# A change to a kernel

A Trainium2 kernel in raw Bass. Each change is traced through the code before it is run; then its result is given, and at the end why.

## The inputs

From the reference program:

~~~python
kernel_name = 'mk_conv_preact_d2_conv_nchw256_0340c3'
~~~

The reference program's inputs, by name, type and shape:

~~~text
x: float32 [8, 256, 128, 128]
L0_conv_w1: float32 [64, 256]
L0_conv_b1: float32 [64]
L0_conv_wd: float32 [64, 1, 3, 3]
L0_conv_bd: float32 [64]
L0_conv_w2: float32 [144, 64]
L0_conv_b2: float32 [144]
L1_conv_Wq: float32 [256, 256]
L1_conv_bq: float32 [256]
L1_conv_Wk: float32 [256, 256]
L1_conv_bk: float32 [256]
L1_conv_Wv: float32 [256, 256]
L1_conv_bv: float32 [256]
~~~

## The kernel

This version passes the check below. Parts that the changes do not touch are left out, as marked.

~~~python
from contextlib import ExitStack
import concourse.bass as bass
from concourse import mybir
F32 = mybir.dt.float32
BF16 = mybir.dt.bfloat16
FP16 = mybir.dt.float16
I32 = mybir.dt.int32
ALU = mybir.AluOpType
ACT = mybir.ActivationFunctionType
P = 128
IMAGES, CH, ROWS, COLS = 8, 256, 128, 128
HALVES = CH // P
PIX = ROWS * COLS
TAPS = 9
KW = 3
GROUPS = 16
GC = CH // GROUPS
CR = 64
NW = TAPS * GROUPS
BR = 4
NB = ROWS // BR
TAIL = 3
LOADS = ((NB - TAIL + 1) // 2, (NB - TAIL) // 2)
BP = BR * COLS
PADW = COLS + 2
RING = 8
ROWT = KW * CH
FILLS = BR * HALVES // 4
PAIRS = ROWS // 2
HEADS = 8
GN_EPS = 1e-5
KSUM_EPS = 1e-6
EXPONENT = 0x7F800000
TINY = 1e-30
W_RANGE = 512.0
BIAS_ROWS = 96
PARTS = 3
DEN_COLS = 32
def two_block_kernel(nc, x, w1t, b1, wd, bd, w2t, b2, wk, bk, wqv_in, bq, bv, ident_in, gmean_in, headmask_in, densel_in, partsel_in, headsel_in, out):
    x_v = x.rearrange("b (h p) r c -> b p h (r c)", p=P)
    out_v = out.rearrange("b (h p) r c -> b p h (r c)", p=P)
    with ExitStack() as ctx:
        def sb(name, shape, dt=F32):
            return ctx.enter_context(nc.sbuf_tensor(name, shape, dt))
        def sem(name):
            return ctx.enter_context(nc.semaphore(name))
        X = sb("X", [P, HALVES, PIX])
        w1_s = sb("w1_s", [P, HALVES, P])
        b1_s = sb("b1_s", [P, 1])
        wd_s = sb("wd_s", [P, TAPS])
        wdiag = sb("wdiag", [P, 2, KW, P])
        zero_row = sb("zero_row", [P, PADW])
        bd_s = sb("bd_s", [P, 1])
# ... lines 54 to 80 left out
        w_last = sb("w_last", [P, 2, GROUPS])
        y = sb("y", [P, 2, KW, PADW])
        y_last = sb("y_last", [CR, COLS])
        y2 = sb("y2", [P, 2, 2, COLS])
        place = sb("place", [P, 2 * KW * CH])
        sums = place[:, :].rearrange("p (s k c) -> p s k c", s=2, k=KW)
        wqv = place[:, 0:HALVES * 2 * CH].rearrange("p (h m) -> p h m", h=HALVES)
        arena = sb("arena", [P, RING * ROWT + 2 * TAPS * CH])
        xt = arena[:, 0:RING * ROWT]
        ring = xt.rearrange("p (r k c) -> p r k c", r=RING, k=KW)
        prod = arena[:, RING * ROWT:].rearrange("p (s k c) -> p s k c", s=2, k=TAPS)
        at = [0]
        def piece(n):
            at[0] += n
            return arena[:, at[0] - n:at[0]]
# ... lines 96 to 98 left out
        XO = CH + 1
# ... lines 100 to 108 left out
        part_rest = piece(CH)[0:1, :]
        part_mid = piece(CH)[0:1, :].bitcast(BF16)[:, 0:CH]
        fold_end = at[0]
        at[0] = RING * ROWT + 2 * TAPS * CH - HALVES * (P + DEN_COLS) - BR * HALVES * P // 2
        fold_start = at[0]
        assert fold_end <= fold_start
        kv_w = piece(HALVES * P).rearrange("p (h n) -> p h n", h=HALVES)
        den_w = piece(HALVES * DEN_COLS).rearrange("p (h n) -> p h n", h=HALVES)
        headsel = piece(BR * HALVES * P // 2).bitcast(BF16).rearrange("p (c h n) -> p c h n", c=BR, h=HALVES)
        assert at[0] <= RING * ROWT + 2 * TAPS * CH
        at[0] = 0
        q_act = piece(2 * HALVES * BP).rearrange("p (s h n) -> p s h n", s=2, h=HALVES)
        q_sb = piece(2 * HALVES * BP).rearrange("p (s h n) -> p s h n", s=2, h=HALVES)
        rden_wide = piece(HALVES * BP).rearrange("p (h n) -> p h n", h=HALVES)
        ratio = piece(HALVES * BP).rearrange("p (h n) -> p h n", h=HALVES)
        rden = piece(P)
        rden_rest = piece(P)
        rden_high = piece(P // 2).bitcast(BF16)
        rden_parts = piece(P // 2).bitcast(BF16)
        tail = piece(TAIL * HALVES * BP).rearrange("p (t h n) -> p t h n", t=TAIL, h=HALVES)
        assert at[0] <= fold_start
        ksum_eps = sb("ksum_eps", [P, HALVES])
        w_max = sb("w_max", [P, 1])
        w_pow = sb("w_pow", [1, 2])
        ps = ctx.enter_context(nc.psum_tensor("ps", [P, 8, 512], F32))
        XT_BANK, W_BANK, INV_BANK = 0, 4, 6
        Y_BANK, Y2_BANK = 3, 3
        KZ_BANK, KT_BANK, KX_BANK = 0, 2, 4
        QZ_BANK, NUM_BANK, DEN_BANK, WIDE_BANK = 0, 4, 6, (7, 6)
        GN_BANK, SHIFT_BANK = 2, 6
        FOLD_BANK = 6
        const_loaded = sem("const_loaded")
        sel_loaded = sem("sel_loaded")
        w_loaded = sem("w_loaded")
        x_loaded = [sem("x_loaded0"), sem("x_loaded1")]
        tail_loaded = sem("tail_loaded")
        x_placed = sem("x_placed")
        out_stored = [sem("out_stored0"), sem("out_stored1")]
        init_done = sem("init_done")
        gn_in = sem("gn_in")
        gn_mm = sem("gn_mm")
        gn_root = sem("gn_root")
        gn_ready = sem("gn_ready")
        xn_ready = sem("xn_ready")
        y_mm = sem("y_mm")
        y_halo = sem("y_halo")
        y_evac = sem("y_evac")
        y2_mm = sem("y2_mm")
        y2_evac = sem("y2_evac")
        xt_mm = sem("xt_mm")
        xt_evac = sem("xt_evac")
        ring_clear = sem("ring_clear")
        w_ready = sem("w_ready")
        w_last_ready = sem("w_last_ready")
        last_made = sem("last_made")
        mult_two = sem("mult_two")
        mult_done = sem("mult_done")
        sum_two = sem("sum_two")
        sum_done = sem("sum_done")
        last_used = sem("last_used")
        inv_ready = sem("inv_ready")
        x1_done = sem("x1_done")
        w_max_in = sem("w_max_in")
        w_max_mm = sem("w_max_mm")
        w_scaled = sem("w_scaled")
        shift_mm = sem("shift_mm")
        bias_ready = sem("bias_ready")
        xs_ready = sem("xs_ready")
        kz_mm = sem("kz_mm")
        kt_mm = sem("kt_mm")
        kl_ready = sem("kl_ready")
        kt_evac = sem("kt_evac")
        k_ready = sem("k_ready")
        kx_done = sem("kx_done")
        fold_in = sem("fold_in")
        fold_mm = sem("fold_mm")
        qz_mm = sem("qz_mm")
        ql_ready = sem("ql_ready")
        qz_read = sem("qz_read")
        q_relu_ready = sem("q_relu_ready")
        q_ready = sem("q_ready")
        den_mm = sem("den_mm")
        rden_ready = sem("rden_ready")
        num_mm = sem("num_mm")
        wide_mm = sem("wide_mm")
        wide_evac = sem("wide_evac")
        num_read = sem("num_read")
        out_ready = sem("out_ready")
        N_CONST = 15
        block = ctx.enter_context(nc.Block())
        def images(eng, image):
            with eng.Fori(0, IMAGES - 1) as i:
                image(i, False)
            image(IMAGES - 1, True)
        def block_steps(eng, step):
            for s in range(-2, 2):
                step(s, s % 2)
            with eng.Fori(1, NB // 2 - 2) as j:
                step(2 * j, 0)
                step(2 * j + 1, 1)
            for s in range(NB - 4, NB):
                step(s, s % 2)
        def ahead(s, n):
            return not isinstance(s, int) or 0 <= s + n < NB
        def first(s, n):
            return isinstance(s, int) and s < n
        @block.sync
        def _(sp):
            for dst, src in ((w1_s[:, :, :], w1t.rearrange("(h p) n -> p h n", p=P)), (b1_s[:, :], b1), (wd_s[:, :], wd),
                             (bd_s[:, :], bd), (w2_s[:, :], w2t), (b2_row[:, :], b2),
                             (bq_s[:, :], bq), (bv_row[:, :], bv), (wk_raw, wk.rearrange("(h p) n -> p h n", p=P)), (bk_row, bk),
                             (ident[:, :], ident_in), (gmean[:, :], gmean_in), (headmask[:, :], headmask_in),
                             (densel[:, :, :], densel_in), (partsel[:, :], partsel_in)):
                sp.dma_start(dst, src).then_inc(const_loaded, 16)
            def load(i, t, par):
                sp.dma_start(X[:, :, bass.ds(t * BP, BP)], x_v[i, :, :, bass.ds(t * BP, BP)]).then_inc(x_loaded[par], 16)
            load(0, 0, 0)
            load(0, 1, 1)
            with sp.Fori(1, LOADS[1]) as j:
                sp.wait_ge(x_loaded[0], 16 * j)
                load(0, 2 * j, 0)
                sp.wait_ge(x_loaded[1], 16 * j)
                load(0, 2 * j + 1, 1)
            sp.wait_ge(x_loaded[0], 16 * LOADS[1])
            load(0, NB - TAIL - 1, 0)
            for t in range(NB - TAIL, NB):
                sp.dma_start(X[:, :, bass.ds(t * BP, BP)], x_v[0, :, :, bass.ds(t * BP, BP)]).then_inc(x_placed, 16)
            def image(i, last):
                def store(t, par):
                    sp.wait_ge(out_ready, NB * i + t + 1)
                    sp.dma_start(out_v[i, :, :, bass.ds(t * BP, BP)], X[:, :, bass.ds(t * BP, BP)]).then_inc(out_stored[par], 16)
                def next_load(t_half, par):
                    if not last:
                        sp.wait_ge(out_stored[par], 16 * (NB // 2 * i + t_half + 1))
                        sp.wait_ge(x_loaded[par], 16 * (LOADS[par] * (i + 1) + t_half))
                        load(i + 1, 2 * t_half + par, par)
                sp.wait_ge(x1_done, PAIRS * (i + 1))
                sp.dma_start(wqv, wqv_in.rearrange("(h p) n -> p h n", p=P)).then_inc(w_loaded, 16)
                sp.wait_ge(gn_ready, 2 * i + 2)
                sp.dma_start(headsel, headsel_in).then_inc(sel_loaded, 16)
                store(0, 0)
                store(1, 1)
                next_load(0, 0)
                with sp.Fori(1, LOADS[1]) as j:
                    store(2 * j, 0)
                    next_load(j - 1, 1)
                    store(2 * j + 1, 1)
                    next_load(j, 0)
                store(NB - TAIL - 1, 0)
                next_load(LOADS[1] - 1, 1)
                store(NB - TAIL, 1)
                next_load(LOADS[0] - 1, 0)
                def place_tail(t):
                    if not last:
                        sp.wait_ge(out_stored[t % 2], 16 * (NB // 2 * i + t // 2 + 1))
                        sp.dma_start(X[:, :, t * BP:(t + 1) * BP], tail[:, t - (NB - TAIL), :, :]).then_inc(x_placed, 16)
                store(NB - 2, 0)
                if not last:
                    sp.wait_ge(tail_loaded, 16 * TAIL * (i + 1))
                place_tail(NB - 3)
                store(NB - 1, 1)
                place_tail(NB - 2)
                place_tail(NB - 1)
            images(sp, image)
            for par in range(2):
                sp.wait_ge(out_stored[par], 16 * (NB // 2) * IMAGES)
        @block.gpsimd
        def _(pool):
            def image(i, last):
                def add_products(s, par, r):
                    row = BR * s + r
                    pool.wait_ge(mult_two, ROWS * i + row + 1)
                    if not (first(s, 1) and r < 2):
                        pool.wait_ge(inv_ready, ROWS * i + row - 1)
                    nc.gpsimd.tensor_tensor(sums[:, r % 2, :, :], prod[:, r % 2, 0:KW, :], prod[:, r % 2, KW:2 * KW, :],
                                            ALU.add).then_inc(sum_two, 1)
                    pool.wait_ge(w_last_ready, ROWS * i + row + 1)
                    if not (first(s, 1) and r < 2):
                        pool.wait_ge(last_used, ROWS * i + row - 1)
                    if r % 2 == 1 and not (isinstance(s, int) and s == NB - 1 and r == BR - 1):
                        pool.wait_ge(xt_evac, FILLS * (NB * i + s) + r // 2 + 2)
                    if first(s, 1) and r == 0:
                        pool.wait_ge(xt_evac, FILLS * NB * i + 1)
                    slot = (BR * par + r + 1) % RING
                    nc.gpsimd.tensor_tensor(
                        prod[:, r % 2, TAPS - 1, :].rearrange("p (g c) -> p g c", c=GC),
                        w_last[:, r % 2, :].unsqueeze(2).to_broadcast([P, GROUPS, GC]),
                        ring[:, slot, KW - 1, :].rearrange("p (g c) -> p g c", c=GC), ALU.mult).then_inc(last_made, 1)
                    pool.wait_ge(mult_done, ROWS * i + row + 1)
                    pool.wait_ge(sum_two, ROWS * i + row + 1)
                    nc.gpsimd.tensor_tensor(sums[:, r % 2, 0, :], sums[:, r % 2, 0, :], prod[:, r % 2, 2 * KW, :],
                                            ALU.add).then_inc(sum_done, 1)
                def add_block(s, par):
                    for r in range(BR):
                        add_products(s, par, r)
                add_block(0, 0)
                add_block(1, 1)
                with pool.Fori(1, NB // 2 - 1) as j:
                    add_block(2 * j, 0)
                    add_block(2 * j + 1, 1)
                add_block(NB - 2, 0)
                add_block(NB - 1, 1)
                def add_output(t):
                    xa = X[:, :, bass.ds(t * BP, BP)]
                    pool.wait_ge(num_read, NB * i + t + 1)
                    nc.gpsimd.tensor_tensor(xa, ratio[:, :, :], xa, ALU.add).then_inc(out_ready, 1)
                def q_sum(t, par):
                    for h in range(HALVES):
                        pool.wait_ge(q_relu_ready, 2 * (NB * i + t) + h + 1)
                        pool.wait_ge(ql_ready, 2 * (NB * i + t) + h + 1)
                        nc.gpsimd.tensor_tensor(q_sb[:, par, h, :], q_sb[:, par, h, :], q_act[:, par, h, :],
                                                ALU.add).then_inc(q_ready, 1)
                q_sum(0, 0)
                q_sum(1, 1)
                with pool.Fori(1, NB // 2) as j:
                    add_output(2 * j - 2)
                    q_sum(2 * j, 0)
                    add_output(2 * j - 1)
                    q_sum(2 * j + 1, 1)
                add_output(NB - 2)
                add_output(NB - 1)
            images(pool, image)
        @block.scalar
        def _(act):
            def gn_guess(n):
                act.wait_ge(gn_in, 3 * n + 3)
                nc.scalar.activation(gn_ln[:, :], gn_var[:, :], ACT.Ln)
                act.drain()
                nc.scalar.activation(gn_r0[:, :], gn_ln[:, :], ACT.Exp, scale=-0.5).then_inc(gn_root, 1)
            def normalise(i, b, par):
                if not first(b, 2):
                    act.wait_ge(xt_mm, FILLS * (NB * i + b - 1))
                for h in range(HALVES):
                    ins = nc.scalar.activation(
                        xn[:, par, h, :, 1:1 + COLS],
                        X[:, h, bass.ds(b * BP, BP)].rearrange("p (r c) -> p r c", r=BR),
                        ACT.Identity, bias=gn_shift[:, h:h + 1], scale=gn_rstd[:, h:h + 1])
                ins.then_inc(xn_ready, 1)
            def y_out(i, b, par):
                act.wait_ge(y_mm, NB * i + b + 1)
                yp = ps[:, Y_BANK, 0:2 * COLS].rearrange("p (r c) -> p r c", r=2)
                def put(lo, dst, src):
                    return nc.scalar.activation(dst, src, ACT.Identity, bias=b1_s[lo:lo + CR, :])
                if first(b, 1):
                    nc.scalar.copy(y[0:CR, par, 0, :], zero_row[0:CR, :])
                else:
                    put(CR, y[CR:P, 1 - par, 2:3, 1:1 + COLS], yp[CR:P, 0:1, :]).then_inc(y_halo, 1)
                    nc.scalar.copy(y[0:CR, par, 0, 1:1 + COLS], y_last[:, :])
                put(CR, y[CR:P, par, 0:2, 1:1 + COLS], yp[CR:P, :, :])
                put(0, y[0:CR, par, 1:3, 1:1 + COLS], yp[0:CR, :, :])
                if not (isinstance(b, int) and b == 0):
                    act.drain()
                put(0, y_last[:, :], yp[0:CR, 1, :]).then_inc(y_evac, 1)
                if isinstance(b, int) and b == NB - 1:
                    nc.scalar.copy(y[CR:P, par, 2, :], zero_row[CR:P, :]).then_inc(y_halo, 1)
            def y2_out(i, b, par):
                act.wait_ge(y2_mm, NB * i + b + 1)
                nc.scalar.activation(y2[:, par, :, :], ps[:, Y2_BANK, 0:2 * COLS].rearrange("p (r c) -> p r c", r=2),
                                     ACT.Identity, bias=bd_s[:, :]).then_inc(y2_evac, 1)
            def xt_out(i, b, par, f):
                if not first(b, 2):
                    act.wait_ge(mult_done, ROWS * i + BR * b - 5 + 2 * f)
                if first(b, 1) and f == 0:
                    act.wait_ge(ring_clear, i + 1)
                act.wait_ge(xt_mm, FILLS * (NB * i + b) + f + 1)
                r = par * BR + 2 * f
                nc.scalar.copy(ring[:, r:r + 2, :, :].rearrange("p r k c -> p (r k c)"),
                               ps[:, XT_BANK:XT_BANK + 3, :].rearrange("p b n -> p (b n)")).then_inc(xt_evac, 1)
            def softplus_log(dst, z, scale=1.0, bias=0.0, z_read=None):
                ins = nc.scalar.activation(dst, z, ACT.Abs, scale=scale, bias=bias)
                if z_read is not None:
                    ins.then_inc(z_read, 1)
                act.drain()
                nc.scalar.activation(dst, dst, ACT.Exp, scale=-1.0)
                act.drain()
                return nc.scalar.activation(dst, dst, ACT.Ln, bias=1.0)
# ... lines 385 to 387 left out
            def image(i, last):
# ... lines 389 to 391 left out
                def step(s, par):
                    if isinstance(s, int) and s == 1:
                        act.wait_ge(x_placed, 16 * TAIL * (i + 1))
                    starts = isinstance(s, int) and s < 0
                    if ahead(s, 2):
                        y_out(i, s + 2, par)
                    if isinstance(s, int) and s == -2:
                        xt_out(i, 0, 0, 0)
                        xt_out(i, 0, 0, 1)
                    if ahead(s, 1):
# ... lines 402 to 404 left out
                        if not starts:
                            xt_out(i, s + 1, 1 - par, 1)
                    if ahead(s, 3) and not (isinstance(s, int) and s == -2):
                        normalise(i, s + 3, 1 - par)
                block_steps(act, step)
                gn_guess(2 * i + 1)
                def k_pair(u, par):
                    act.wait_ge(kz_mm, PAIRS * i + u + 1)
                    if not first(u, 2):
                        act.wait_ge(k_ready, PAIRS * i + u - 1)
                    softplus_log(k_act[:, par, :], ps[:, KZ_BANK + par, :], k_unscale[:, 1:2]).then_inc(kl_ready, 1)
                    act.wait_ge(kt_mm, PAIRS * i + u + 1)
                    if not first(u, 2):
                        act.wait_ge(kx_done, PAIRS * i + u - 1)
                    nc.scalar.copy(xt_sb[:, par, :, 0:CH], ps[:, KT_BANK + par, :].rearrange("p (t m) -> p t m", t=2)
                                   ).then_inc(kt_evac, 1)
# ... lines 421 to 425 left out
                def q_log(t, par):
                    for h in range(HALVES):
                        act.wait_ge(qz_mm, 2 * (NB * i + t) + h + 1)
                        softplus_log(q_act[:, par, h, :], ps[:, QZ_BANK + 2 * par + h, :],
                                     bias=q_bias[:, h:h + 1], z_read=qz_read).then_inc(ql_ready, 1)
                def wide_out(t):
                    for h in range(HALVES):
                        act.wait_ge(wide_mm, 2 * (NB * i + t) + h + 1)
                        if h == 0 and not first(t, 1):
                            act.wait_ge(num_read, NB * i + t)
                        nc.scalar.copy(rden_wide[:, h, :], ps[:, WIDE_BANK[h], :]).then_inc(wide_evac, 1)
# ... lines 437 to 455 left out
        def _(dve):
            def stat(t):
                for h in range(HALVES):
                    nc.vector.bn_stats(stats[:, h, bass.ds(t, 1), :], X[:, h, bass.ds(t * BP, BP)])
            def stat_loaded(n, t, t_half, par):
                dve.wait_ge(x_loaded[par], 16 * (LOADS[par] * n + t_half + 1))
                stat(t)
            def groupnorm_start():
                dve.drain()
                for h in range(HALVES):
                    ins = nc.vector.bn_aggr(mean_var[:, h, :], stats[:, h, :, :].rearrange("p t s -> p (t s)"))
                ins.then_inc(gn_in, 1)
            def groupnorm_end(n, meanwhile=None):
# ... lines 469 to 477 left out
                nc.vector.scalar_tensor_tensor(gn_var[:, :], ps[:, GN_BANK, 4:6], GN_EPS, gn_avg[:, :],
                                               ALU.add, ALU.add).then_inc(gn_in, 1)
                if meanwhile is not None:
                    meanwhile()
# ... lines 482 to 485 left out
                dve.drain()
                nc.vector.tensor_scalar(gn_t[:, :], gn_t[:, :], -0.5, 1.5, ALU.mult, ALU.add)
                dve.drain()
                nc.vector.tensor_tensor(gn_rstd[:, :], gn_r0[:, :], gn_t[:, :], ALU.mult)
                dve.drain()
                nc.vector.tensor_scalar(gn_neg[:, :], gn_mean[:, :], -1.0, None, ALU.mult)
                nc.vector.scalar_tensor_tensor(gn_shift[:, :], gn_mean[:, :], -1.0, gn_rstd[:, :],
                                               ALU.mult, ALU.mult).then_inc(gn_ready, 1)
            def in_parts(parts, row, n):
                dve.drain()
                nc.vector.tensor_copy(parts[0:1, 0:n], row)
                dve.drain()
                nc.vector.tensor_tensor(part_rest[:, 0:n], row, parts[0:1, 0:n], ALU.subtract)
                dve.drain()
                nc.vector.tensor_copy(part_mid[:, 0:n], part_rest[:, 0:n])
                dve.drain()
                nc.vector.tensor_copy(parts[32:33, 0:n], part_mid[:, 0:n])
                nc.vector.tensor_tensor(part_rest[:, 0:n], part_rest[:, 0:n], part_mid[:, 0:n], ALU.subtract)
                dve.drain()
                return nc.vector.tensor_copy(parts[64:65, 0:n], part_rest[:, 0:n])
            nc.vector.memset(y[:, :, :, :], 0.0)
            nc.vector.memset(wdiag[:, :, :, :], 0.0)
            nc.vector.memset(b2_parts[:, :], 0.0)
            nc.vector.memset(k_parts[:, :], 0.0)
            nc.vector.memset(one_row, 1.0)
            nc.vector.memset(ones_bf[:, :], 1.0)
            nc.vector.memset(zero_row[:, :], 0.0)
            nc.vector.memset(xn[:, :, :, :, 0:1], 0.0)
            nc.vector.memset(xn[:, :, :, :, PADW - 1:PADW], 0.0)
            dve.wait_ge(const_loaded, 16 * N_CONST)
            dve.drain()
            for half in range(2):
                lane = slice(half * CR, (half + 1) * CR)
                for e in range(2):
                    for o in range(2):
                        kh = 2 * e + half - o
                        if not 0 <= kh < KW:
                            continue
                        for kw in range(KW):
                            nc.vector.tensor_scalar(wdiag[lane, e, kw, o * CR:(o + 1) * CR], ident[lane, lane],
                                                    wd_s[lane, kh * KW + kw:kh * KW + kw + 1], None, ALU.mult)
            in_parts(b2_parts, b2_row[:, :], NW).then_inc(init_done, 1)
            nc.vector.tensor_reduce(w_max[:, :], wk_raw.rearrange("p h m -> p (h m)"), mybir.AxisListType.X, ALU.max,
                                    apply_absolute_value=True).then_inc(w_max_in, 1)
            dve.wait_ge(w_max_mm, 1)
            nc.vector.tensor_reduce(w_pow[:, 0:1], ps[0:1, GN_BANK, 0:P], mybir.AxisListType.X, ALU.max)
            dve.drain()
            nc.vector.tensor_scalar(w_pow[:, 0:1], w_pow[:, 0:1], TINY, None, ALU.max)
            dve.drain()
            nc.vector.tensor_scalar(w_pow[:, 0:1].bitcast(I32), w_pow[:, 0:1].bitcast(I32), EXPONENT, None, ALU.bitwise_and)
            dve.drain()
            nc.vector.tensor_scalar(w_pow[:, 1:2], w_pow[:, 0:1], 1.0 / W_RANGE, None, ALU.mult)
            dve.drain()
            nc.vector.reciprocal(w_pow[:, 0:1], w_pow[:, 1:2]).then_inc(w_max_in, 1)
            dve.wait_ge(w_max_mm, 2)
            nc.vector.tensor_copy(k_unscale[:, :], ps[:, GN_BANK, 0:2])
            dve.drain()
            nc.vector.tensor_scalar(wk_raw, wk_raw, k_unscale[:, 0:1], None, ALU.mult)
            nc.vector.tensor_scalar(bk_row, bk_row, k_unscale[0:1, 0:1], None, ALU.mult)
            dve.drain()
            nc.vector.tensor_copy(wk_parts[:, 0, :, :], wk_raw)
            dve.drain()
            nc.vector.tensor_tensor(wk_parts[:, 1, :, :], wk_raw, wk_parts[:, 0, :, :], ALU.subtract)
            in_parts(k_parts, bk_row, CH)
            with dve.Fori(0, LOADS[1]) as j:
                stat_loaded(0, 2 * j, j, 0)
                stat_loaded(0, 2 * j + 1, j, 1)
            stat_loaded(0, NB - TAIL - 1, LOADS[0] - 1, 0)
            dve.wait_ge(x_placed, 16 * TAIL)
            for t in range(NB - TAIL, NB):
                stat(t)
            groupnorm_start()
            groupnorm_end(0)
            def image(i, last):
                def products(s, par, r):
                    row = BR * s + r
                    dve.wait_ge(w_ready, ROWS * i + row + 1)
                    if not (first(s, 1) and r < 2):
                        dve.wait_ge(sum_done, ROWS * i + row - 1)
                    nc.vector.tensor_copy(w_last[:, r % 2, :], ps[:, W_BANK + r % 2, NW - GROUPS:NW]).then_inc(w_last_ready, 1)
                    def multiply(lo, hi, slot):
                        kws = min(hi - lo, KW)
                        places = ring[:, slot:slot + (hi - lo + KW - 1) // KW, 0:kws, :]
                        return nc.vector.tensor_tensor(
                            prod[:, r % 2, lo:hi, :].rearrange("p k (g c) -> p (k g) c", c=GC),
                            ps[:, W_BANK + r % 2, GROUPS * lo:GROUPS * hi].unsqueeze(2).to_broadcast(
                                [P, GROUPS * (hi - lo), GC]),
                            places.rearrange("p r k (g c) -> p (r k g) c", c=GC), ALU.mult)
                    if first(s, 1) and r == 0:
                        dve.wait_ge(xt_evac, FILLS * NB * i + 1)
                    above = (BR * par + r - 1) % RING
                    if above == RING - 1:
                        multiply(0, KW, above)
                        multiply(KW, 2 * KW, 0).then_inc(mult_two, 1)
                    else:
                        multiply(0, 2 * KW, above).then_inc(mult_two, 1)
                    if r % 2 == 1 and not (isinstance(s, int) and s == NB - 1 and r == BR - 1):
                        dve.wait_ge(xt_evac, FILLS * (NB * i + s) + r // 2 + 2)
                    if not (first(s, 1) and r < 2):
                        dve.wait_ge(last_used, ROWS * i + row - 1)
                    multiply(2 * KW, TAPS - 1, (BR * par + r + 1) % RING).then_inc(mult_done, 1)
                def add_rows(s, pair):
                    q = 2 * s + pair
                    dve.wait_ge(inv_ready, ROWS * i + 2 * q + 2)
                    xa = X[:, :, bass.ds(q * 2 * COLS, 2 * COLS)]
                    nc.vector.tensor_tensor(xa, ps[:, INV_BANK + pair, :].rearrange("p (h n) -> p h n", h=2), xa,
                                            ALU.add).then_inc(x1_done, 1)
                def step(s, par):
                    if not ahead(s, 0):
                        return
                    products(s, par, 0)
                    products(s, par, 1)
                    if not first(s, 1):
                        add_rows(s - 1, 1)
                    products(s, par, 2)
                    if isinstance(s, int) and s == NB - 1:
                        nc.vector.memset(xt[:, 0:ROWT], 0.0)
                        dve.drain()
                    products(s, par, 3)
                    if not first(s, 1):
                        dve.wait_ge(x1_done, PAIRS * i + 2 * s)
                        stat(s - 1)
                    add_rows(s, 0)
                nc.vector.memset(ring[:, RING - 1, :, :], 0.0).then_inc(ring_clear, 1)
                dve.drain()
                dve.wait_ge(x_placed, 16 * TAIL * (i + 1))
                block_steps(dve, step)
                add_rows(NB - 1, 1)
                dve.drain()
                stat(NB - 1)
                groupnorm_start()
                groupnorm_end(2 * i + 1)
                nc.vector.memset(xt_sb[:, :, :, CH:XO], 1.0)
                def split_x(u, par):
                    if not first(u, 2):
                        dve.wait_ge(kt_mm, PAIRS * i + u - 1)
                    for h in range(HALVES):
                        nc.vector.tensor_scalar(xs[:, par, h, :], X[:, h, bass.ds(u * 2 * COLS, 2 * COLS)],
                                                gn_rstd[:, h:h + 1], gn_shift[:, h:h + 1], ALU.mult, ALU.add)
                    dve.drain()
                    nc.vector.tensor_copy(x_parts[:, par, 0, :, :], xs[:, par, :, :])
                    dve.drain()
                    nc.vector.tensor_tensor(x_parts[:, par, 1, :, :], xs[:, par, :, :], x_parts[:, par, 0, :, :],
                                            ALU.subtract).then_inc(xs_ready, 1)
                def k_sum(u, par):
                    dve.wait_ge(kl_ready, PAIRS * i + u + 1)
                    if not first(u, 2):
                        dve.wait_ge(kx_done, PAIRS * i + u - 1)
                    k = k_sb[:, par, :, :].rearrange("p t m -> p (t m)")
                    nc.vector.tensor_scalar(k, ps[:, KZ_BANK + par, :], k_unscale[:, 1:2], 0.0, ALU.mult, ALU.max)
                    dve.drain()
                    nc.vector.tensor_tensor(k, k, k_act[:, par, :], ALU.add).then_inc(k_ready, 1)
                dve.drain()
                split_x(0, 0)
# ... lines 640 to 645 left out
                dve.wait_ge(shift_mm, i + 1)
                nc.vector.tensor_tensor(q_bias[:, :], ps[:, SHIFT_BANK, 0:HALVES], bq_s[:, :], ALU.add).then_inc(bias_ready, 1)
                with dve.Fori(1, PAIRS // 2) as j:
                    split_x(2 * j, 0)
# ... lines 650 to 657 left out
                dve.drain()
                nc.vector.tensor_scalar(ksum_eps[:, :], kx_sb[:, :, CH], KSUM_EPS, None, ALU.add)
                dve.drain()
                for h in range(HALVES):
# ... lines 662 to 669 left out
                def q_relu(t, par):
                    for h in range(HALVES):
                        dve.wait_ge(qz_read, 2 * (NB * i + t) + h + 1)
                        nc.vector.tensor_scalar(q_sb[:, par, h, :], ps[:, QZ_BANK + 2 * par + h, :], q_bias[:, h:h + 1], 0.0,
                                                ALU.add, ALU.max).then_inc(q_relu_ready, 1)
                def reciprocals(t):
                    dve.wait_ge(den_mm, NB * i + t + 1)
                    nc.vector.reciprocal(rden, ps[:, DEN_BANK, 0:P])
                    dve.drain()
                    nc.vector.tensor_copy(rden_high, rden)
                    dve.drain()
                    nc.vector.scalar_tensor_tensor(rden_rest, rden_high, partsel[:, 0:1], rden, ALU.mult, ALU.add)
                    dve.drain()
                    nc.vector.tensor_copy(rden_high, rden_rest)
                    dve.drain()
                    nc.vector.scalar_tensor_tensor(rden_parts, rden_high, partsel[:, 1:2], rden_rest,
                                                   ALU.mult, ALU.add).then_inc(rden_ready, 1)
                def output(t):
                    dve.wait_ge(num_mm, NB * i + t + 1)
                    dve.wait_ge(wide_evac, 2 * (NB * i + t + 1))
                    if not first(t, 1):
                        dve.wait_ge(out_ready, NB * i + t)
                    nc.vector.tensor_tensor(ratio[:, :, :], ps[:, NUM_BANK:NUM_BANK + 2, :], rden_wide[:, :, :],
                                            ALU.mult).then_inc(num_read, 1)
                LAG = 4
# ... lines 695 to 729 left out
        def _(pe):
            mm = nc.tensor.matmul
            def groupnorm(n):
                pe.wait_ge(gn_in, 3 * n + 1)
                mm(ps[:, GN_BANK, 0:4], gmean[:, :], mean_var[:, :, :].rearrange("p h s -> p (h s)"),
                   start=True, stop=True).then_inc(gn_mm, 1)
                pe.wait_ge(gn_in, 3 * n + 2)
                mm(ps[:, GN_BANK, 4:6], gmean[:, :], gn_dev[:, :], start=True, stop=True).then_inc(gn_mm, 1)
            pe.wait_ge(init_done, 1)
            pe.wait_ge(w_max_in, 1)
            mm(ps[0:1, GN_BANK, 0:P], w_max[:, :], ident[:, :], start=True, stop=True).then_inc(w_max_mm, 1)
            pe.wait_ge(w_max_in, 2)
            mm(ps[:, GN_BANK, 0:2], one_row, w_pow[:, :], start=True, stop=True).then_inc(w_max_mm, 1)
            groupnorm(0)
            def image(i, last):
                def y_of(b, par):
                    pe.wait_ge(xn_ready, NB * i + b + 1)
                    if not first(b, 1):
                        pe.wait_ge(y_evac, NB * i + b)
                    if not first(b, 2):
                        pe.wait_ge(y2_evac, NB * i + b - 1)
                    for h in range(HALVES):
                        for half in range(2):
                            lane = slice(half * CR, (half + 1) * CR)
                            ins = mm(ps[lane, Y_BANK, 0:2 * COLS].rearrange("p (r c) -> p r c", r=2), w1_s[:, h, lane],
                                     xn[:, par, h, 1 - half::2, 1:1 + COLS], start=(h == 0), stop=(h == HALVES - 1))
                    ins.then_inc(y_mm, 1)
                def fill(b, par, f):
                    if not (first(b, 1) and f == 0):
                        pe.wait_ge(xt_evac, FILLS * (NB * i + b) + f)
                    for c in range(2 * KW * HALVES):
                        r, kw, h = 2 * f + c // (KW * HALVES), c // HALVES % KW, c % HALVES
                        ins = mm(ps[:, XT_BANK + c // 4, c % 4 * P:(c % 4 + 1) * P], xn[:, par, h, r, kw:kw + COLS], ident[:, :],
                                 start=True, stop=True, is_transpose=True)
                    ins.then_inc(xt_mm, 1)
                def depthwise(b, par):
                    pe.wait_ge(y_halo, NB * i + b + 1)
                    pe.wait_ge(y_evac, NB * (i + 1) if isinstance(b, int) and b == NB - 1 else NB * i + b + 2)
                    if not first(b, 1):
                        pe.wait_ge(y2_evac, NB * i + b)
                    for e in range(2):
                        for kw in range(KW):
                            ins = mm(ps[:, Y2_BANK, 0:2 * COLS].rearrange("p (r c) -> p r c", r=2), wdiag[:, e, kw, :],
                                     y[:, par, e:e + 2, kw:kw + COLS], start=(e == 0 and kw == 0),
                                     stop=(e == 1 and kw == KW - 1))
                    ins.then_inc(y2_mm, 1)
                def weights(s, par, pair):
                    row = BR * s + 2 * pair
                    if pair == 0:
                        pe.wait_ge(y2_evac, NB * i + s + 1)
                    if not (first(s, 1) and pair == 0):
                        pe.wait_ge(mult_done, ROWS * i + row)
                    for r in range(2):
                        mm(ps[:, W_BANK + r, 0:NW], ones_bf[:, 0:P], b2_parts[:, :], start=True, stop=False)
                    for r in range(2):
                        lane = slice(r * CR, (r + 1) * CR)
                        mm(ps[:, W_BANK + r, 0:NW], y2[lane, par, pair, :], w2_s[lane, :],
                           start=False, stop=True).then_inc(w_ready, 1)
                def gather_last(s, par, r):
                    pe.wait_ge(last_made, ROWS * i + BR * s + r + 1)
                    if not first(s, 1) and r % 2 == 0:
                        pe.wait_ge(x1_done, PAIRS * i + 2 * s + r // 2 - 1)
                    pe.wait_ge(mult_done, ROWS * i + BR * s + r + 1)
                    for h in range(HALVES):
                        o = h * 256 + (r % 2) * P
                        for k in (TAPS - 2, TAPS - 1):
                            ins = mm(ps[:, INV_BANK + r // 2, o:o + P], prod[:, r % 2, k, h * P:(h + 1) * P], ident[:, :],
                                     start=(r % 2 == 0 and h == 0 and k == TAPS - 2), stop=False, is_transpose=True)
                    ins.then_inc(last_used, 1)
                def gather(s, par, r):
                    pe.wait_ge(sum_done, ROWS * i + BR * s + r + 1)
                    for h in range(HALVES):
                        o = h * 256 + (r % 2) * P
                        for k in range(KW):
                            ins = mm(ps[:, INV_BANK + r // 2, o:o + P], sums[:, r % 2, k, h * P:(h + 1) * P], ident[:, :],
                                     start=False, stop=(r % 2 == 1 and h == 1 and k == KW - 1), is_transpose=True)
                    ins.then_inc(inv_ready, 1)
                def step(s, par):
                    now, before, nxt, nxt2 = ahead(s, 0), ahead(s, -1), ahead(s, 1), ahead(s, 2)
                    if not now:
                        y_of(s + 2, par)
                        if s == -2:
                            for f in range(FILLS):
                                fill(0, 0, f)
                        else:
                            depthwise(0, 0)
                        return
                    weights(s, par, 0)
                    if before:
                        gather_last(s - 1, 1 - par, 2)
                        gather(s - 1, 1 - par, 2)
                        gather_last(s - 1, 1 - par, 3)
                        gather(s - 1, 1 - par, 3)
                    if nxt2:
                        y_of(s + 2, par)
                    if nxt:
                        fill(s + 1, 1 - par, 0)
                    weights(s, par, 1)
                    gather_last(s, par, 0)
                    gather(s, par, 0)
                    if nxt:
                        depthwise(s + 1, 1 - par)
                    gather_last(s, par, 1)
                    gather(s, par, 1)
                    if nxt:
                        fill(s + 1, 1 - par, 1)
                block_steps(pe, step)
                for r in (2, 3):
                    gather_last(NB - 1, 1, r)
                    gather(NB - 1, 1, r)
                groupnorm(2 * i + 1)
                def k_of(u, par):
                    pe.wait_ge(xs_ready, PAIRS * i + u + 1)
                    if not first(u, 2):
                        pe.wait_ge(k_ready, PAIRS * i + u - 1)
                    for t in range(2):
                        z = ps[:, KZ_BANK + par, t * CH:(t + 1) * CH]
                        mm(z, ones_bf[:, 0:P], k_parts[:, :], start=True, stop=False)
                        for h in range(HALVES):
                            for xp, wp in ((0, 0), (0, 1), (1, 0)):
                                ins = mm(z, x_parts[:, par, xp, h, t * P:(t + 1) * P], wk_parts[:, wp, h, :],
                                         start=False, stop=(h == 1 and xp == 1))
                    ins.then_inc(kz_mm, 1)
                    if not first(u, 2):
                        pe.wait_ge(kt_evac, PAIRS * i + u - 1)
                    for t in range(2):
                        for h in range(HALVES):
                            o = t * CH + h * P
                            ins = mm(ps[:, KT_BANK + par, o:o + P], xs[:, par, h, t * P:(t + 1) * P], ident[:, :],
                                     start=True, stop=True, is_transpose=True)
                    ins.then_inc(kt_mm, 1)
                def kx_add(u, par):
                    pe.wait_ge(k_ready, PAIRS * i + u + 1)
                    pe.wait_ge(kt_evac, PAIRS * i + u + 1)
                    for t in range(2):
                        for h in range(HALVES):
                            ins = mm(ps[:, KX_BANK + h, 0:XO], k_sb[:, par, t, h * P:(h + 1) * P], xt_sb[:, par, t, :],
                                     start=(first(u, 1) and t == 0), stop=(isinstance(u, int) and u == PAIRS - 1 and t == 1))
                    ins.then_inc(kx_done, 1)
                k_of(0, 0)
# ... lines 870 to 883 left out
                def q_of(t, par, h):
                    if not first(t, 2):
                        pe.wait_ge(q_ready, 2 * (NB * i + t) + h - 3)
                    z = ps[:, QZ_BANK + 2 * par + h, :]
                    for ih in range(HALVES):
                        ins = mm(z, wqv[:, ih, h * P:(h + 1) * P], X[:, ih, bass.ds(t * BP, BP)], start=(ih == 0), stop=(ih == 1))
                    ins.then_inc(qz_mm, 1)
                q_of(0, 0, 0)
                pe.wait_ge(fold_in, 3 * i + 1)
                for h in range(HALVES):
                    mm(ps[0:1, FOLD_BANK, h * P:(h + 1) * P], kx_sb[:, h, CH:XO], ident[:, :], start=True, stop=True)
                for ih in range(HALVES):
                    for h in range(HALVES):
                        o = ih * CH + h * P
                        ins = mm(ps[:, FOLD_BANK + 1, o:o + P], kx_sb[:, h, ih * P:(ih + 1) * P], ident[:, :],
                                 start=True, stop=True, is_transpose=True)
                ins.then_inc(fold_mm, 1)
                q_of(0, 0, 1)
                pe.wait_ge(fold_in, 3 * i + 2)
                for h in range(HALVES):
                    kv = ps[:, FOLD_BANK, h * P:(h + 1) * P]
                    for ih in range(HALVES):
                        mm(kv, kxt_sb[:, ih, h * P:(h + 1) * P], wqv[:, ih, CH + h * P:CH + (h + 1) * P],
                           start=(ih == 0), stop=False)
                    ins = mm(kv, ksum_row[:, h * P:(h + 1) * P], bv_row[:, h * P:(h + 1) * P],
                             start=False, stop=True)
                ins.then_inc(fold_mm, 1)
                pe.wait_ge(fold_in, 3 * i + 3)
                def denominators(t, par):
                    pe.wait_ge(q_ready, 2 * (NB * i + t) + 2)
                    if not first(t, 1):
                        pe.wait_ge(wide_evac, 2 * (NB * i + t))
                    for h in range(HALVES):
                        for c in range(BR):
                            ins = mm(ps[32 * c:32 * c + DEN_COLS, DEN_BANK, 0:P], den_w[:, h, :],
                                     q_sb[:, par, h, c * P:(c + 1) * P], start=(h == 0), stop=(h == 1),
                                     tile_position=(0, 32 * c))
                    ins.then_inc(den_mm, 1)
                def numerators(t, par):
                    if not first(t, 1):
                        pe.wait_ge(num_read, NB * i + t)
                    for h in range(HALVES):
                        ins = mm(ps[:, NUM_BANK + h, :], kv_w[:, h, :], q_sb[:, par, h, :], start=True, stop=True)
                    ins.then_inc(num_mm, 1)
                def widen(t):
                    pe.wait_ge(rden_ready, NB * i + t + 1)
                    for h in range(HALVES):
                        for c in range(BR):
                            ins = mm(ps[:, WIDE_BANK[h], c * P:(c + 1) * P], headsel[:, c, h, :], rden_parts[:, :],
                                     start=True, stop=True)
                        ins.then_inc(wide_mm, 1)
                def c_step(t, par, more):
                    if more:
                        q_of(t + 1, 1 - par, 0)
                    denominators(t, par)
                    if more:
                        q_of(t + 1, 1 - par, 1)
                    numerators(t, par)
                    widen(t)
                pe.wait_ge(sel_loaded, 16 * (i + 1))
                c_step(0, 0, True)
                c_step(1, 1, True)
                with pe.Fori(1, NB // 2 - 1) as j:
                    c_step(2 * j, 0, True)
                    c_step(2 * j + 1, 1, True)
                c_step(NB - 2, 0, True)
                c_step(NB - 1, 1, False)
                if not last:
                    groupnorm(2 * i + 2)
                    pe.wait_ge(num_read, NB * (i + 1))
            images(pe, image)
_OUT = "out_dram"
def kernel(**inputs):
# ... lines 957 to 960 left out
    w1t = a["L0_conv_w1"].T
    w2t = a["L0_conv_w2"].reshape(GROUPS, TAPS, CR).transpose(2, 1, 0).reshape(CR, NW)
    arrays = {
        "x": a["x"],
        "w1t": np.concatenate([w1t, w1t], axis=1),
        "b1": np.concatenate([a["L0_conv_b1"]] * 2).reshape(P, 1),
        "wd": np.concatenate([a["L0_conv_wd"].reshape(CR, TAPS)] * 2),
        "bd": np.concatenate([a["L0_conv_bd"]] * 2).reshape(P, 1),
        "w2t": np.concatenate([w2t, w2t]),
        "b2": a["L0_conv_b2"].reshape(GROUPS, TAPS).T.reshape(1, NW),
        "wk": a["L1_conv_Wk"].T,
        "bk": a["L1_conv_bk"].reshape(1, CH),
# ... lines 973 to 989 left out
    arrays = {f"{k}_in": np.ascontiguousarray(v) for k, v in arrays.items()}
    nc = bacc.Bacc("TRN2", target_bir_lowering=False, num_devices=1)
    args = [nc.dram_tensor(k, v.shape, mybir.dt.from_np(v.dtype), kind="ExternalInput").ap() for k, v in arrays.items()]
    args.append(nc.dram_tensor(_OUT, (IMAGES, CH, ROWS, COLS), F32, kind="ExternalOutput").ap())
# ... lines 994 to 997 left out
~~~

## The check

Each version is built for the chip and then run in the instruction-level simulator with its race detector on. The run must end, and the outputs must be finite and agree with the reference within bounds. A version can fail by a data race, a semaphore race, a deadlock, NaN or inf, wrong values, a read of memory that it has not written, or a refusal by the build. The simulator fills memory that was never written with NaN and refuses most reads of bytes that still belong to an earlier tile.

## Change 1, to the kernel above

~~~diff
--- before.py
+++ after.py
@@ -163,7 +163,6 @@
         last_made = sem("last_made")
         mult_two = sem("mult_two")
         mult_done = sem("mult_done")
-        sum_two = sem("sum_two")
         sum_done = sem("sum_done")
         last_used = sem("last_used")
         inv_ready = sem("inv_ready")
@@ -281,7 +280,7 @@
                     if not (first(s, 1) and r < 2):
                         pool.wait_ge(inv_ready, ROWS * i + row - 1)
                     nc.gpsimd.tensor_tensor(sums[:, r % 2, :, :], prod[:, r % 2, 0:KW, :], prod[:, r % 2, KW:2 * KW, :],
-                                            ALU.add).then_inc(sum_two, 1)
+                                            ALU.add).then_inc(sum_done, 1)
                     pool.wait_ge(w_last_ready, ROWS * i + row + 1)
                     if not (first(s, 1) and r < 2):
                         pool.wait_ge(last_used, ROWS * i + row - 1)
@@ -294,10 +293,6 @@
                         prod[:, r % 2, TAPS - 1, :].rearrange("p (g c) -> p g c", c=GC),
                         w_last[:, r % 2, :].unsqueeze(2).to_broadcast([P, GROUPS, GC]),
                         ring[:, slot, KW - 1, :].rearrange("p (g c) -> p g c", c=GC), ALU.mult).then_inc(last_made, 1)
-                    pool.wait_ge(mult_done, ROWS * i + row + 1)
-                    pool.wait_ge(sum_two, ROWS * i + row + 1)
-                    nc.gpsimd.tensor_tensor(sums[:, r % 2, 0, :], sums[:, r % 2, 0, :], prod[:, r % 2, 2 * KW, :],
-                                            ALU.add).then_inc(sum_done, 1)
                 def add_block(s, par):
                     for r in range(BR):
                         add_products(s, par, r)
@@ -562,6 +557,7 @@
                     dve.wait_ge(w_ready, ROWS * i + row + 1)
                     if not (first(s, 1) and r < 2):
                         dve.wait_ge(sum_done, ROWS * i + row - 1)
+                        dve.wait_ge(last_made, ROWS * i + row - 1)
                     nc.vector.tensor_copy(w_last[:, r % 2, :], ps[:, W_BANK + r % 2, NW - GROUPS:NW]).then_inc(w_last_ready, 1)
                     def multiply(lo, hi, slot):
                         kws = min(hi - lo, KW)
@@ -792,9 +788,9 @@
                     pe.wait_ge(mult_done, ROWS * i + BR * s + r + 1)
                     for h in range(HALVES):
                         o = h * 256 + (r % 2) * P
-                        for k in (TAPS - 2, TAPS - 1):
+                        for k in range(2 * KW, TAPS):
                             ins = mm(ps[:, INV_BANK + r // 2, o:o + P], prod[:, r % 2, k, h * P:(h + 1) * P], ident[:, :],
-                                     start=(r % 2 == 0 and h == 0 and k == TAPS - 2), stop=False, is_transpose=True)
+                                     start=(r % 2 == 0 and h == 0 and k == 2 * KW), stop=False, is_transpose=True)
                     ins.then_inc(last_used, 1)
                 def gather(s, par, r):
                     pe.wait_ge(sum_done, ROWS * i + BR * s + r + 1)
~~~

### Trace

1. The hunks in order.
- The semaphore `sum_two` is removed.
- Pool's two-slab add into `sums[:, r % 2, :, :]` now increments `sum_done`.
- Pool loses its waits on `mult_done` and `sum_two`, and the second add, `sums[.., 0, :] += prod[.., 2 * KW, :]`.
- DVE `products` gains `last_made >= ROWS*i + row - 1` for rows that are not the first two.
- PE `gather_last` transposes k = 6, 7, 8 instead of 7, 8; `start` moves to k == 6.

2. Is the sum still complete? Before: sums[0] = p0+p3+p6, sums[1] = p1+p4, sums[2] = p2+p5, plus p7, p8 from `gather_last`. After: sums hold p0+p3, p1+p4, p2+p5, and p6, p7, p8 go through the PE. Nine taps each enter once.

3. Does the start flag sit on the first write of the bank? For r=0, h=0, k=6 is first in `range(6, 9)`, so start falls there. r=1 and h=1 write other columns of the same bank with start false; their bits were cleared by that first matmul, so the first write overwrites and later ones add. Those are fp32 transposes accumulating, the same form as k=7, 8. The Trainium skill's PSUM page says an fp32 transpose sets the bits. The bank's data is safe from the earlier reader: `x1_done` is awaited at r % 2 == 0, unchanged.

4. Who writes prod slab 6 before PE reads it? `multiply(2 * KW, TAPS - 1, ...)` covers lo=6, hi=8, so slabs 6 and 7, then increments `mult_done`. `gather_last` waits `mult_done >= ROWS*i + BR*s + r + 1`. Slab 8 waits on `last_made`. All three are covered.

5. Who overwrites slab 6 while PE reads? DVE two rows later waits `last_used >= ROWS*i + row - 1` before that multiply. `last_used` increments on the last transpose; matmuls complete in order. For row 2 the threshold is 1, meaning row 0 was read. Closed. At an image start with r < 2 the waits are skipped, but DVE reaches the next image only after `groupnorm_end`, fed by stats that follow `add_rows(NB - 1, 1)`, which waits `inv_ready` at the image's full count. This holds as before.

6. Slabs 0..5: DVE overwrites them after `sum_done >= ROWS*i + row - 1`. Pool's only reader is now the first add, which increments `sum_done`. Row 2 waits 1: row 0's add complete. Closed.

7. `w_last[:, r % 2, :]`: formerly `sum_done` came after Pool's `last_made` instruction, so it covered its read of w_last. Now it does not. The new wait `last_made >= row - 1` comes before the `tensor_copy` to w_last; row 2 waits 1, row 0's product complete. Closed.

8. Ring slots: who relied on the old `sum_done` for Pool's read of `ring[:, slot, KW - 1, :]`? ACT `xt_out(b, f)` waits `mult_done >= ROWS*i + 4b - 5 + 2f`, besides `xt_mm`. At b=2, f=0: mult_done >= 3, i.e. rows 0..2. It writes slots 0, 1. Pool row r reads slot r+1: row 0 reads slot 1, row 7 of the previous turn slot 0. So is Pool's row 0 slot-1 read complete? mult_done=3 implies DVE passed row 2's `last_made >= 1`, so row 0 is complete. At f=1: mult_done >= 5, slots 2, 3, read by Pool rows 1 and 2; row 4's wait gives last_made >= 3, rows 0..2. Closed. At b=3, f=0: mult_done >= 7, slots 4, 5, Pool rows 3 and 4; row 6 gives last_made >= 5. Closed.

9. DVE memset of `xt[:, 0:ROWT]`, slot 0, after products row 126: Pool's last reader of slot 0 is row 119. Row 126's wait gives 125 made. Row 127 reads slot 0 after the memset; Pool waits `w_last_ready` for row 127, which follows the memset and drain. The image-start memset of slot 7: readers are row 126 by Pool and DVE; inv_ready at full count needs last_made through `gather_last`. Closed.

10. `sums` writes: Pool waits `inv_ready >= row - 1`, the gather of row-2. PE reads after `sum_done >= row + 1`, now the first add. Row counting: one increment per row, all by Pool. Intermediate in-order increments hold, since each Pool instruction on one semaphore comes from one queue. Consecutive Pool instructions: the add and the w_last product touch different slabs (0..5 and 8), so the GPSIMD page's core warning does not apply.

11. Pool lost its `mult_done` wait. Its slab 8 write waits `last_used >= row - 1`; its ring read waits `xt_evac`. For even r, say row 2, slot 3 was filled with f=1, and row 1's wait `xt_evac >= 2` already passed. Row 0 waits xt_evac >= 1. Can Pool overrun and make a semaphore wait ambiguous? `mult_two` and `w_last_ready` bound it per row.

12. Later phases reuse `place` and `arena`: `wqv` over `place` waits x1_done full, so all gathers, hence all adds, are done. The prod region reused by `headsel` waits gn_ready. Part buffers in the arena follow groupnorm. Closed.

13. Deadlock? DVE row r needs last_made of row r-2. Pool needs last_used of row r-2 minus its own, w_last_ready of its row, and mult_two. PE's `gather_last` r-2 needs last_made and mult_done of r-2, both earlier than row r. PE's `weights(s, par, 1)` precedes `gather_last(s, par, 0)` and needs only `mult_done` of rows 0, 1. No cycle.

14. Weighed: the riskiest new access is ACT's ring refill against Pool's ring read, closed by `dve.wait_ge(last_made, ROWS * i + row - 1)` ahead of the awaited `mult_done`. The fp32 sum only changes order. The forecast is a pass.

Verdict before the run: it passes the check (chance of passing: 91 in 100).

### Result

The version passed the check. It also gave the right result on a Trainium2 chip.

## Why change 1 passed

A near version failed with a data race:

~~~text
RaceCondition: Single-core race (core 0)
WRITE(w_last) without proper synchronization with prior op READ(w_last) which is Pool instruction #7, but this WRITE is only synchronized with Pool instructions through #6.
Prior Instruction I-401 :  PL TensorTensor wait:S[xt_evac]>=R[Pool_tmp_398] out=[dt.float32@arena_set+8192:[[10752, 128], [1, 256]]] in=[dt.float32@w_last_set:[[32, 128], [1, 16], [0, 16]], dt.float32@arena_set+1280:[[10752, 128], [1, 256]]] op=AluOpType.mult  update:S[last_made]++1
[cut]
~~~

From that version to this one:

~~~diff
--- before.py
+++ after.py
@@ -558,4 +558,5 @@
                     if not (first(s, 1) and r < 2):
                         dve.wait_ge(sum_done, ROWS * i + row - 1)
+                        dve.wait_ge(last_made, ROWS * i + row - 1)
                     nc.vector.tensor_copy(w_last[:, r % 2, :], ps[:, W_BANK + r % 2, NW - GROUPS:NW]).then_inc(w_last_ready, 1)
                     def multiply(lo, hi, slot):
~~~

Removing the second Pool add splits what `sum_done` used to prove. In the earlier kernel it was incremented by the last of Pool's three instructions for a row, behind the product that reads `w_last` and `ring`. Now the first add increments it, before that product. DVE's `tensor_copy` into `w_last[:, r % 2, :]` two rows later therefore needs its own evidence: `dve.wait_ge(last_made, ROWS * i + row - 1)`.

The near version lacks only that line. Its message names a `w_last` read by Pool #7, which updates `last_made`, while the write is synchronized only through #6. That instruction's offsets (output in prod at 6144 + 2048, slab 8; ring input at 768 + 512, slot 1) and its `xt_evac` wait fit row 0. The writer is likely DVE's row 2 copy, and #6 likely row 0's add.

The same line also carries ACT's ring refill. `xt_out` waits on `mult_done`, besides `xt_mm`: for block 2, f = 0, value 3 means DVE passed row 2's `last_made >= 1`, so Pool's slot 1 read is finished.

The sum stays whole: `sums` carry taps 0 to 5, and PE transposes slabs 6, 7 and 8, with `start` on the bank's first write. The PSUM page gives the bit rule. The deciding rule, from code and message: a semaphore covers reads only through the instruction that increments it.

The trace in hindsight. The forecast was right. Step 7 decided it, and step 8 extended the same wait to the ring; its values 3, 5 and 7 recount correctly.

Step 9, "readers are row 126 by Pool and DVE": DVE row 127 also reads slot 7, through slots 6 and 7.

Step 12, "Part buffers in the arena follow groupnorm": both printed `in_parts` calls run before the first `groupnorm_start()`. The layout and any later use are partly left out.

Step 13, "Pool needs last_used of row r-2 minus its own": for row r - 2 Pool waits for `last_used` of row r - 4.

The run settles the doubts about deadlock and the accumulated value; the chip's result was right too.

To carry over. When a semaphore's increment moves to an earlier instruction on its engine, list every buffer the later instructions read and find what now orders each one's next writer, including writers on other engines that relied on the old count indirectly.
